# A change to a kernel

A Trainium2 kernel in raw Bass. Each change is traced through the code before it is run; then its result is given, and at the end why.

## The inputs

The reference program's inputs, by name, type and shape:

~~~text
x: float32 [2, 256, 128]
ctx_1024: float32 [2, 512, 128]
mask_BxS2_bk0: bool [2, 512]
L0_attn_Wq: float32 [128, 128]
L0_attn_Wk: float32 [128, 128]
L0_attn_Wv: float32 [128, 128]
L0_attn_Wp: float32 [128, 128]
L0_attn_bp: float32 [128]
L0_attn_conv_w: float32 [128, 3]
L0_attn_conv_b: float32 [128]
L0_xattn_Wq_c: float32 [128, 128]
L0_xattn_bq_c: float32 [128]
L0_xattn_Wk_s: float32 [128, 128]
L0_xattn_bk_s: float32 [128]
L0_xattn_Wv_s: float32 [128, 128]
L0_xattn_bv_s: float32 [128]
L0_xattn_Wq_s: float32 [128, 128]
L0_xattn_bq_s: float32 [128]
L0_xattn_Wk_c: float32 [128, 128]
L0_xattn_bk_c: float32 [128]
L0_xattn_Wv_c: float32 [128, 128]
L0_xattn_bv_c: float32 [128]
L0_xattn_Wg: float32 [128, 256]
L0_xattn_bg: float32 [128]
L0_ffn_gate_w: float32 [64, 128]
L0_ffn_gate_bias: float32 [64]
L0_ffn_eg_w: float32 [64, 64, 128]
L0_ffn_eu_w: float32 [64, 64, 128]
L0_ffn_ed_w: float32 [64, 128, 64]
L0_ffn_sg_w: float32 [128, 128]
L0_ffn_su_w: float32 [128, 128]
L0_ffn_sd_w: float32 [128, 128]
L1_attn_w_q: float32 [128, 16, 64]
L1_attn_w_k: float32 [128, 16, 64]
L1_attn_w_v: float32 [128, 16, 64]
L1_attn_w_o: float32 [128, 16, 64]
L1_xattn_Wq: float32 [128, 128]
L1_xattn_bq: float32 [128]
L1_xattn_Wk: float32 [128, 128]
L1_xattn_bk: float32 [128]
L1_xattn_Wv: float32 [128, 128]
L1_xattn_bv: float32 [128]
L1_xattn_Wo: float32 [128, 128]
L1_xattn_bo: float32 [128]
L1_ffn_router_w: float32 [8, 128]
L1_ffn_w_fc: float32 [8, 128, 512]
L1_ffn_b_fc: float32 [8, 512]
L1_ffn_w_proj: float32 [8, 512, 128]
L1_ffn_b_proj: float32 [8, 128]
~~~

## The kernel

This version passes the check below. Parts that the changes do not touch are left out, as marked.

~~~python
from contextlib import ExitStack
import numpy as np
import concourse.bass as bass
from concourse import mybir
F32 = mybir.dt.float32
F32R = mybir.dt.float32r
U8 = mybir.dt.uint8
ALU = mybir.AluOpType
ACT = mybir.ActivationFunctionType
AX = mybir.AxisListType.X
D = 128
NB = 2
S = 256
SC = 512
T = NB * S
C = NB * SC
TT = T // 128
HD = 8
NH = 16
E0, I0 = 64, 64
G0, TG0, K0 = 8, 4, 6
NP = E0 // 2
KQ = 64
HP = NH // 2
E1, H1, K1 = 8, 512, 2
HC = H1 // 128
NEG = -1.0e30
IDENT = [("ident", D)]
FRONT = [("xT", T), ("WkvT", 2 * D), ("WqT", D)]
LOCAL = [("conv", 4), ("blocks", D), ("heads", NH), ("x_tok", T), ("WpT", D)]
CROSS = [("ctxT", C), ("KsT_w", D), ("QsT_w", D), ("Vs_w", D), ("QcT_w", D), ("KcT_w", D), ("Vc_w", D),
         ("gate_w", 2 * D), ("cols", 5)]
ROUTE = [("gw", E0), ("reset8", TT * G0), ("reset64", TT * E0), ("rw", E1)]
HEADS = [("wo", NH * KQ), ("causal", 128), ("half", 2)]
MASKED = [("Kr_w", 4 * D), ("Qr_w", 4 * D), ("V_w", D), ("O_w", D), ("qb", 4), ("kb", 4), ("sel", 5)]
PACKS = {"ident": IDENT, "front": FRONT, "local": LOCAL, "cross": CROSS, "route": ROUTE, "heads": HEADS, "masked": MASKED}
ROWS = [("bp", D), ("bvs", D), ("bvc", D), ("gbias", E0), ("bv", D), ("bo", D)]
SEL_LO_Q, SEL_LO_K, SEL_MASK, SEL_MAX, SEL_MAXES = range(5)
REPS = 3
HROWS = 32
ROW_MAX, ROW_MASK = REPS * HD, REPS * HD + 1
VW = HD + 1
def width(pack):
    return sum(n for _, n in pack)
def build(nc, packs, rows, bproj, maskin, pairs_w, heads_w, up_w, down_w, out):
    with ExitStack() as ctx:
# ... lines 47 to 53 left out
        def sb(name, shape, dt=F32, stack=ctx):
            return stack.enter_context(nc.sbuf_tensor(name, shape, dt))
        def sem(name):
            return ctx.enter_context(nc.semaphore(name))
        psum = ctx.enter_context(nc.psum_tensor("psum", [128, 8, 512], F32))
# ... lines 59 to 62 left out
        x_tok = sb("x_tok", [128, TT, D])
        res = sb("res", [128, TT, D])
        stats = sb("stats", [128, TT, 6])
        mv = sb("mv", [128, TT, 2])
        vare = sb("vare", [128, TT])
        rstd = sb("rstd", [128, TT])
# ... lines 69 to 71 left out
        xT = sb("xT_f32", [128, T])
        xh = sb("xh", [128, T], F32R)
        xl = sb("xl", [128, T], F32R)
        identr = sb("identr", [128, 128], F32R)
        causr = sb("causr", [128, 128], F32R)
        KX = sb("k4_packed", [128, 4, C], F32R)
# ... lines 78 to 105 left out
        def place(n):
            o = 0
            for name, w in PACKS[n]:
                at[name] = pk[n][:, o:o + w]
                o += w
# ... lines 111 to 113 left out
        for name, w in ROWS:
            at[name] = rowb[:, o:o + w]
            o += w
        ident = at["ident"]
        s_in = {n: sem("in_" + n) for n in [*PACKS, "rows", "bproj", "mask"]}
        s_y = sem("y_summed")
        s_res = sem("residual_biased")
        s_var = sem("variance")
        s_rstd = sem("rstd_powed")
        s_xn = sem("x_tile_normed")
        s_xT = sem("x_transposed")
        s_xh = sem("x_hi")
        s_xl = sem("x_lo")
        s_out = sem("output_stored")
        s_dve = sem("dve_step")
        s_pool = sem("pool_step")
        s_mh = sem("minus_half_set")
        block = ctx.enter_context(nc.Block())
        count = {"dve": 0, "pool": 0}
        def dstep(dve, ins):
            count["dve"] += 1
            ins.then_inc(s_dve, 1)
            dve.wait_ge(s_dve, count["dve"])
        def pstep(pool, ins):
            count["pool"] += 1
            ins.then_inc(s_pool, 1)
            pool.wait_ge(s_pool, count["pool"])
        def tiles(ap, n=TT):
            return ap.rearrange("p (t d) -> p t d", t=n)
        Y = tiles(psum[:, 7, :])
        def norm_vector(dve, n, zz=Y):
            dve.wait_ge(s_y, n + 1)
            for i in range(TT):
                ins = dve.bn_stats(stats[:, i, :], zz[:, i, :])
            dstep(dve, ins)
            for i in range(TT):
                ins = dve.bn_aggr(mv[:, i, :], stats[:, i, :])
            dstep(dve, ins)
            dve.tensor_scalar(vare[:], mv[:, :, 1], 1e-5, None, ALU.add).then_inc(s_var, 1)
            dve.wait_ge(s_rstd, n + 1)
            for i in range(TT):
                dve.tensor_scalar(x_tok[:, i, :], zz[:, i, :], mv[:, i, 0:1], rstd[:, i:i + 1],
                                  ALU.subtract, ALU.mult).then_inc(s_xn, 1)
        def norm_pool(pool, n):
            pool.wait_ge(s_var, n + 1)
            if n == 0:
                pool.wait_ge(s_mh, 1)
            pool.tensor_tensor(rstd[:], vare[:], mhalf[:], ALU.pow).then_inc(s_rstd, 1)
        def norm_tensor(pe, n):
            for i in range(TT):
                pe.wait_ge(s_xn, n * TT + i + 1)
                ins = pe.transpose(psum[:, 6, i * 128:i * 128 + 128], x_tok[:, i, :], ident)
            ins.then_inc(s_xT, 1)
        def norm_scalar(act, n):
            act.wait_ge(s_xT, n + 1)
            act.activation(xT[:] if n == 0 else xh[:], psum[:, 6, :], ACT.Copy).then_inc(s_xh, 1)
        def load_table(act, func):
            act.activation(unused[:], one1[:], func)
        def norm_lo(dve, n):
            dve.wait_ge(s_xh, n + 1)
            dve.tensor_tensor(xl[:], psum[:, 6, :], xh[:].bitcast(F32), ALU.subtract).then_inc(s_xl, 1)
        def residual_first(pe, r):
            pe.matmul(psum[:, 7, :], ident, r.rearrange("p t d -> p (t d)"), start=True, stop=False,
                      skip_group_check=True)
        def three(pe, out_, wh, wl, ah, al, start=True, stop=True, skip=False):
            pe.matmul(out_, wh, ah, start=start, stop=False, skip_group_check=skip)
            pe.matmul(out_, wl, ah, start=False, stop=False, skip_group_check=skip)
            return pe.matmul(out_, wh, al, start=False, stop=stop, skip_group_check=skip)
        def three_early(pe, n, out_, wh, wl):
            pe.wait_ge(s_xh, n + 1)
            pe.matmul(out_, wh, xh[:], start=True, stop=False)
            pe.matmul(out_, wl, xh[:], start=False, stop=False)
            pe.wait_ge(s_xl, n)
            return pe.matmul(out_, wh, xl[:], start=False, stop=True)
        kmin = sb("kmin", [128, TT, D], stack=early)
        kphi = sb("kphi", [128, TT, D], stack=early)
        qmin = sb("qmin", [128, T], stack=early)
        qphi = sb("qphi", [128, T], stack=early)
        v_one = sb("v_one", [128, TT, D + 1], stack=early)
# ... lines 193 to 219 left out
        def context_kq(pe, k):
            w, h = (at["KsT_w"], at["QsT_w"])[k // 2], k % 2
            if k == 0:
                pe.wait_ge(s_in["cross"], 16)
            if k >= 2:
                pe.wait_ge(s_cev, k - 1)
            pe.matmul(psum[:, 4 + k % 2, :], w, at["ctxT"][:, h * 512:h * 512 + 512],
                      start=True, stop=True).then_inc(s_cps, 1)
        def stage0_tensor(pe):
            pe.wait_ge(s_in["front"], 16)
            for a in range(2):
# ... lines 231 to 233 left out
                ins.then_inc(s_kv, 1)
            pe.matmul(psum[:, 0, :], at["WqT"], at["xT"], start=True, stop=True).then_inc(s_q, 1)
            pe.wait_ge(s_phi, 1)
            pe.wait_ge(s_v, 1)
# ... lines 238 to 276 left out
        def mask_rows(dve):
            sel = at["sel"]
            dve.wait_ge(s_in["mask"], 16)
            dve.wait_ge(s_in["masked"], 16)
            dstep(dve, dve.tensor_scalar(km[:], maskb[:], -NEG, NEG, ALU.mult, ALU.add))
            dve.tensor_scalar(kones[:], km[:], sel[:, SEL_MASK:SEL_MASK + 1], sel[:, SEL_MAXES:SEL_MAXES + 1],
                              ALU.mult, ALU.add).then_inc(s_mk, 1)
        def stage0_vector(dve):
            dve.wait_ge(s_kv, 1)
            dve.tensor_scalar(kmin[:], tiles(psum[:, 1, :]), 0.0, None, ALU.min).then_inc(s_km, 1)
            dve.wait_ge(s_ke, 1)
            dve.scalar_tensor_tensor(kphi[:], tiles(psum[:, 1, :]), 0.0, kmin[:], ALU.max, ALU.add).then_inc(s_phi, 1)
            dve.wait_ge(s_q, 1)
            dve.tensor_scalar(qmin[:], psum[:, 0, :], 0.0, None, ALU.min).then_inc(s_km, 1)
            dve.wait_ge(s_ke, 2)
            dve.scalar_tensor_tensor(qphi[:], psum[:, 0, :], 0.0, qmin[:], ALU.max, ALU.add).then_inc(s_phi, 1)
# ... lines 293 to 322 left out
        def stage0_scalar(act):
            act.wait_ge(s_km, 1)
            act.activation(kmin[:], kmin[:], ACT.Exp).then_inc(s_ke, 1)
            act.wait_ge(s_kv, 2)
            act.activation(v_one[:, :, 0:D], tiles(psum[:, 2, :]), ACT.Copy).then_inc(s_v, 1)
            act.wait_ge(s_km, 2)
            act.activation(qmin[:], qmin[:], ACT.Exp).then_inc(s_ke, 1)
# ... lines 330 to 337 left out
        def stage0_pool(pool):
            pool.memset(mhalf[:], -0.5).then_inc(s_mh, 1)
            pool.memset(v_one[:, :, D:D + 1], 1.0).then_inc(s_vone, 1)
            pstep(pool, pool.memset(one1[:], 1.0))
            pool.wait_ge(s_in["ident"], 16)
            pool.tensor_tensor(identr[:], ident, one1[:].broadcast_to([128, 128]), ALU.mult).then_inc(s_ir, 1)
            pool.wait_ge(s_in["local"], 16)
            pool.wait_ge(s_in["rows"], 16)
            pool.tensor_tensor(res[:], tiles(at["x_tok"]),
                               at["bp"].rearrange("p (o d) -> p o d", o=1).broadcast_to([128, TT, D]),
                               ALU.add).then_inc(s_res, 1)
# ... lines 349 to 369 left out
        def k4_tensor(pe, n, bank):
            if n >= 6:
                pe.wait_ge(s_k4a, n - 1)
            c = slice(n % 2 * 512, n % 2 * 512 + 512)
            pe.matmul(psum[:, bank, :], at["Kr_w"][:, n // 2 * D:n // 2 * D + D], at["ctxT"][:, c],
                      start=True, stop=False)
            pe.matmul(psum[:, bank, :], identr[:], kones[:, c], start=False, stop=True).then_inc(s_k4, 1)
        def k4_scalar(act, n, bank):
            act.wait_ge(s_k4, n + 1)
            if n >= 4:
                act.wait_ge(s_k4d, n - 3)
            bias = at["kb"][:, n // 2:n // 2 + 1]
            act.activation(kxf[:, n % 4, :], psum[:, bank, :], ACT.Identity, bias=bias)
            act.activation(kxr[:, n % 4, :], psum[:, bank, :], ACT.Identity, bias=bias).then_inc(s_k4a, 1)
        def k4_pool(pool, n, part):
            if part == 0:
                pool.wait_ge(s_k4a, n + 1)
                pstep(pool, pool.tensor_tensor(
                    kxr[:, n % 4, :].bitcast(F32), kxr[:, n % 4, :].bitcast(F32),
                    at["sel"][:, SEL_LO_K:SEL_LO_K + 1].broadcast_to([128, 512]), ALU.mult))
            else:
                pool.tensor_tensor(KX[:, n // 2, n % 2 * 512:n % 2 * 512 + 512], kxr[:, n % 4, :].bitcast(F32),
                                   kxf[:, n % 4, :], ALU.add).then_inc(s_k4d, 1)
        def v4_tensor(pe):
            for i in range(C // 128):
                ins = pe.matmul(psum[:, (4, 6)[i // 4], i % 4 * 128:i % 4 * 128 + 128],
                                at["ctxT"][:, i * 128:i * 128 + 128], at["V_w"], start=True, stop=True)
                if i % 4 == 3:
                    ins.then_inc(s_v4, 1)
        def v4_scalar(act):
            for a in range(2):
                act.wait_ge(s_v4, a + 1)
                act.activation(vf[:, 4 * a:4 * a + 4, :, :],
                               psum[:, (4, 6)[a], :].rearrange("p (t h d) -> p t h d", t=4, h=NH),
                               ACT.Copy).then_inc(s_v4a, 1)
        def v4_pool(pool):
            pool.wait_ge(s_v4a, 2)
            pool.tensor_tensor(Vx[:, :, :, 0:HD], vf,
                               at["bv"].rearrange("p (o h d) -> p o h d", o=1, h=NH).broadcast_to([128, 8, NH, HD]),
                               ALU.add).then_inc(s_vp, 1)
# ... lines 410 to 443 left out
        s_o2c = sem("context_attended_copied")
        s_g = sem("gate_summed")
        s_gt = sem("gate_tanh")
        s_mix = sem("gated")
        s_hbg = sem("half_gate_bias")
        BK2 = [0, 1, 7, 2]
        def s2_at(k):
            return psum[:, BK2[k // 2], k % 2 * S:k % 2 * S + S]
        def stage1_tensor(pe):
            pe.wait_ge(s_xh, 1)
            pe.matmul(psum[:, 0, :], at["QcT_w"], xT[:], start=True, stop=True).then_inc(s_p1, 1)
            pe.matmul(psum[:, 1, :], at["KcT_w"], xT[:], start=True, stop=True).then_inc(s_p1, 1)
            pe.wait_ge(s_p1c, 1)
            pe.wait_ge(s_cev, 4)
            pe.wait_ge(s_cvd, 1)
            for i in range(TT):
                pe.matmul(psum[:, 3 + i, :], QcT[:, i * 128:i * 128 + 128], KsT[:, i // 2 * SC:i // 2 * SC + SC],
                          start=True, stop=True).then_inc(s_s1, 1)
            for i in range(TT):
                ins = pe.matmul(psum[:, 2, i * 128:i * 128 + 128], xT[:, i * 128:i * 128 + 128], at["Vc_w"],
                                start=True, stop=True)
            ins.then_inc(s_p1, 1)
# ... lines 466 to 515 left out
        def stage1_scalar(act):
# ... lines 517 to 528 left out
            for b in range(NB):
                act.wait_ge(s_t1, b + 1)
                act.activation(P1T[:, b, :, :].rearrange("p (a j) s -> p a (j s)", a=2),
                               psum[:, 3 + 2 * b:5 + 2 * b, :], ACT.Copy).then_inc(s_t1c, 1)
            stage2_early_scalar(act)
            act.wait_ge(s_o1, 1)
            act.activation(c2s[:], psum[:, 3, :], ACT.Copy).then_inc(s_o1c, 1)
            act.wait_ge(s_o2, 1)
            act.activation(s2c[:], psum[:, 4, :], ACT.Copy).then_inc(s_o2c, 1)
            act.wait_ge(s_g, 1)
            act.wait_ge(s_hbg, 1)
            act.activation(gth[:], psum[:, 6, :], ACT.Tanh, bias=hbg[:, 0:1], scale=0.5).then_inc(s_gt, 1)
            for n in range(2, 4):
                k4_scalar(act, n, n - 2)
            norm_scalar(act, 1)
        def stage1_vector(dve):
            dve.tensor_scalar(hbg[:], at["cols"][:, 4:5], 0.5, None, ALU.mult).then_inc(s_hbg, 1)
            for i in range(TT):
                dve.wait_ge(s_s1, i + 1)
                dstep(dve, dve.tensor_reduce(mx1[:, i:i + 1], psum[:, 3 + i, :], AX, ALU.max))
                dve.tensor_scalar(mx1[:, i:i + 1], mx1[:, i:i + 1], -SCALE1, None, ALU.mult).then_inc(s_m1, 1)
            dve.wait_ge(s_p1, 3)
            dve.tensor_tensor(Vc[:], tiles(psum[:, 2, :]),
                              at["bvc"].rearrange("p (o d) -> p o d", o=1).broadcast_to([128, TT, D]),
                              ALU.add).then_inc(s_p1v, 1)
            for k in range(4):
                dve.wait_ge(s_s2, k + 1)
                m = mx2[:, 2 * k:2 * k + 2]
                dstep(dve, dve.tensor_reduce(m, psum[:, BK2[k], :].rearrange("p (a s) -> p a s", a=2), AX, ALU.max))
                dve.tensor_scalar(m, m, -SCALE1, None, ALU.mult).then_inc(s_m2, 1)
            dve.wait_ge(s_e1, TT)
            dstep(dve, dve.reciprocal(sm1[:], sm1[:]))
            for i in range(TT):
                dve.tensor_scalar(P1[:, i, :], P1[:, i, :], sm1[:, i:i + 1], None, ALU.mult).then_inc(s_n1, 1)
            dve.wait_ge(s_e2, 8)
            dstep(dve, dve.reciprocal(sm2[:], sm2[:]))
# ... lines 565 to 581 left out
        def stage1_pool(pool):
            constants_pool(pool)
            norm_pool(pool, 1)
# ... lines 585 to 614 left out
        LOOPS = (NP - 4) // 4
        def bc(ap, n):
            return ap.rearrange("p (a o) -> p a o", o=1).broadcast_to([128, ap.shape[1], n])
# ... lines 618 to 633 left out
        def normalised(dve, v, chosen, n, eps, done):
            c_ = comb[:].rearrange("p t e -> p (t e)")[:, 0:TT * n].rearrange("p (t e) -> p t e", t=TT)
            dstep(dve, dve.tensor_tensor(c_, v, chosen, ALU.mult))
            dstep(dve, dve.tensor_reduce(wsum[:], c_, AX, ALU.add))
            if eps:
                dstep(dve, dve.tensor_scalar(wsum[:], wsum[:], eps, None, ALU.add))
            dstep(dve, dve.reciprocal(wsum[:], wsum[:]))
            dve.tensor_tensor(c_, c_, bc(wsum[:], n), ALU.mult).then_inc(done, 1)
        def load_pair(sp, p, slot):
            sp.dma_start(raw[:, slot, :], pairs_w[p + 1, :, :]).then_inc(s_gu[slot], 16)
        def stage2_sync(sp):
            for p in range(-1, 3):
                load_pair(sp, p, p % 4)
            with sp.Fori(0, LOOPS) as it:
                for j in range(4):
                    sp.wait_ge(s_wlo, it * 4 + j + 1)
                    load_pair(sp, it * 4 + j + 3, (j + 3) % 4)
            sp.wait_ge(s_wlo, NP - 3)
            load_pair(sp, NP - 1, (NP - 1) % 4)
        def constants_pool(pool):
            pool.wait_ge(s_in["route"], 16)
            pstep(pool, pool.tensor_copy(gwh[:], at["gw"]))
            pool.tensor_tensor(gwl[:], at["gw"], gwh[:].bitcast(F32), ALU.subtract)
            pstep(pool, pool.tensor_copy(rwh[:], at["rw"]))
            pool.tensor_tensor(rwl[:], at["rw"], rwh[:].bitcast(F32), ALU.subtract)
            pool.wait_ge(s_in["heads"], 16)
            pool.tensor_copy(causr[:], at["causal"]).then_inc(s_const, 1)
        def pair_lo(pool, p, slot):
            pool.wait_ge(s_whi, p + 2)
            pool.tensor_tensor(wlo[:, slot, :], raw[:, slot, 0:384], whi[:, slot, 0:384].bitcast(F32),
                               ALU.subtract).then_inc(s_wlo, 1)
        def stage2_pool(pool):
            for p in range(-1, 2):
# ... lines 667 to 685 left out
        def pair_h_hi(act, p, par):
            act.wait_ge(s_h, p + 2)
            act.activation(hhi[:, par, :], hh[:, par, :], ACT.Copy).then_inc(s_hhi, 1)
        def pair_hi(act, slot, turn):
            act.wait_ge(s_gu[slot], turn * 16 + 16)
            act.activation(whi[:, slot, :], raw[:, slot, :], ACT.Copy).then_inc(s_whi, 1)
        def pair_silu(act, p, par):
            act.wait_ge(s_pg, p + 2)
            act.wait_ge(s_h1, p)
            act.activation(sg[:, par, :], psum[:, par, :], ACT.Silu).then_inc(s_silu, 1)
        def stage2_early_scalar(act):
            for p in range(-1, 2):
                pair_hi(act, p % 4, 0)
        def stage2_scalar(act):
            act.wait_ge(s_lg, 1)
            act.activation(score[:], psum[:, 5, 0:TT * E0].rearrange("p (t e) -> p t e", t=TT), ACT.Tanh,
                           scale=0.5).then_inc(s_th, 1)
            act.wait_ge(s_pg, 1)
            act.activation(sg[:, 1, :], psum[:, 1, :], ACT.Silu).then_inc(s_silu, 1)
# ... lines 705 to 709 left out
            act.wait_ge(s_cT, 1)
            act.activation(combT[:], psum[:, 6, :], ACT.Copy).then_inc(s_combT, 1)
            pair_h_hi(act, -1, 1)
            with act.Fori(0, LOOPS) as it:
# ... lines 714 to 725 left out
            act.wait_ge(s_d, NP + 1)
            act.activation(moeT[:], psum[:, 6, :], ACT.Copy).then_inc(s_mT, 1)
            norm_scalar(act, 2)
        def pair_h1(dve, p, par):
            dve.wait_ge(s_silu, p + 2)
            dve.wait_ge(s_pu, p + 2)
            dve.tensor_tensor(h1[:, par, :], psum[:, 2 + par, :], sg[:, par, :], ALU.mult).then_inc(s_h1, 1)
        def pair_h(dve, p, par):
            dve.wait_ge(s_pc, p + 1)
            dve.wait_ge(s_h1, p + 2)
            if not isinstance(p, int) or p > 0:
                dve.wait_ge(s_hhi, p)
            dve.tensor_tensor(hh[:, par, :], psum[:, 4 + par, :], h1[:, par, :], ALU.mult).then_inc(s_h, 1)
        def pair_h_lo(dve, p, par):
            dve.wait_ge(s_hhi, p + 2)
            dve.tensor_tensor(hlo[:, par, :], hh[:, par, :], hhi[:, par, :].bitcast(F32), ALU.subtract).then_inc(s_hlo, 1)
        def stage2_vector(dve):
            dve.wait_ge(s_th, 1)
# ... lines 744 to 755 left out
            dstep(dve, dve.tensor_copy(combhl[:, :, 0:E0].bitcast(F32R), comb[:]))
            dve.tensor_tensor(combhl[:, :, E0:2 * E0], comb[:], combhl[:, :, 0:E0], ALU.subtract).then_inc(s_comb, 1)
            pair_h1(dve, -1, 1)
            dve.wait_ge(s_h1, 1)
# ... lines 760 to 775 left out
        def pair_gate_up(pe, p, slot, par):
            pe.wait_ge(s_wlo, p + 2)
            if not isinstance(p, int) or p > 0:
                pe.wait_ge(s_h1, p)
            three(pe, psum[:, par, :], whi[:, slot, 0:128], wlo[:, slot, 0:128], xh[:], xl[:]).then_inc(s_pg, 1)
            three(pe, psum[:, 2 + par, :], whi[:, slot, 128:256], wlo[:, slot, 128:256], xh[:], xl[:]).then_inc(s_pu, 1)
        def pair_spread(pe, p, slot, par):
            if not isinstance(p, int) or p > 1:
                pe.wait_ge(s_h, p)
            pe.matmul(psum[:, 4 + par, :], whi[:, slot, 384:512], combT[:], start=True, stop=True).then_inc(s_pc, 1)
        def pair_down(pe, p, slot, par, first=False, last=False):
            pe.wait_ge(s_hlo, p + 2)
            three(pe, psum[:, 6, :], whi[:, slot, 256:384], wlo[:, slot, 256:384], hhi[:, par, :], hlo[:, par, :],
                  start=first, stop=last, skip=True).then_inc(s_d, 1)
        def stage2_tensor(pe):
            pe.wait_ge(s_xh, 2)
            pe.wait_ge(s_const, 1)
            for i in range(TT):
                t, o_ = slice(i * 128, i * 128 + 128), psum[:, 5, i * E0:i * E0 + E0]
                pe.matmul(o_, xh[:, t], gwh[:], start=True, stop=False)
                pe.matmul(o_, xh[:, t], gwl[:], start=False, stop=False)
                pe.wait_ge(s_xl, 1)
                ins = pe.matmul(o_, xl[:, t], gwh[:], start=False, stop=True)
            ins.then_inc(s_lg, 1)
            pair_gate_up(pe, -1, 3, 1)
            pair_gate_up(pe, 0, 0, 0)
            v4_tensor(pe)
            pe.wait_ge(s_v4a, 1)
            k4_tensor(pe, 4, 4)
            pe.wait_ge(s_v4a, 2)
            k4_tensor(pe, 5, 6)
            k4_tensor(pe, 6, 4)
            k4_tensor(pe, 7, 6)
            residual_first(pe, x_tok[:])
            pe.wait_ge(s_k4a, 8)
            pe.wait_ge(s_comb, 1)
            for i in range(TT):
                ins = pe.transpose(psum[:, 6, i * 128:i * 128 + 128], combhl[:, i, :], ident)
            ins.then_inc(s_cT, 1)
            pair_gate_up(pe, 1, 1, 1)
            pe.wait_ge(s_combT, 1)
            pair_spread(pe, 0, 0, 0)
            pair_down(pe, -1, 3, 1, first=True)
            pair_spread(pe, 1, 1, 1)
            with pe.Fori(0, LOOPS) as it:
                for j in range(4):
                    pair_gate_up(pe, it * 4 + j + 2, (j + 2) % 4, j % 2)
                    pair_down(pe, it * 4 + j, j, j % 2)
                    pair_spread(pe, it * 4 + j + 2, (j + 2) % 4, j % 2)
            for p in range(NP - 4, NP):
                if p + 2 < NP:
                    pair_gate_up(pe, p + 2, (p + 2) % 4, p % 2)
                pair_down(pe, p, p % 4, p % 2, last=p == NP - 1)
                if p + 2 < NP:
                    pair_spread(pe, p + 2, (p + 2) % 4, p % 2)
            pe.wait_ge(s_mT, 1)
            for i in range(TT):
                ins = pe.matmul(Y[:, i, :], moeT[:, i * 128:i * 128 + 128], ident, start=False, stop=True,
                                skip_group_check=True)
            ins.then_inc(s_y, 1)
            norm_tensor(pe, 2)
        UN = 2 * HP
# ... lines 838 to 840 left out
        QS = sb("q_heads_scaled", [128, HP, T], stack=late)
        KS = sb("k_heads", [128, HP, T], stack=late)
        VS = sb("v_heads", [128, TT, HP, 128], stack=late)
        PP = sb("probs", [128, 3, 2, 384], stack=late)
        PT = sb("probs_T", [128, 2, 2, 384], stack=late)
# ... lines 846 to 865 left out
        heads_o = at["wo"].rearrange("p (n w) -> p n w", n=HP)
        FIRST = [j for p in range(4) for j in (("q", p), ("k", p))] + [("v", i) for i in range(TT)]
        FIRST += [j for p in range(4, HP) for j in (("q", p), ("k", p))]
        PROJ = FIRST + [("v", TT + i) for i in range(TT)]
        PBANK = [j % 6 for j in range(len(FIRST))] + [4, 5, 6, 4]
        by_act = [kind == "q" or (kind == "v" and n in (0, 2)) for kind, n in PROJ]
        def copied(j):
            return (s_ja, sum(by_act[:j + 1])) if by_act[j] else (s_jd, j + 1 - sum(by_act[:j + 1]))
        def stage3_sync(sp):
            sp.wait_ge(s_xn, 2 * TT)
            sp.wait_ge(s_k4d, 8)
            for p in range(HP):
                sp.dma_start(wsr[:, p, :], heads_w[p, :, :]).then_inc(s_wsr[p], 16)
        def head_split(pool, p):
            pool.wait_ge(s_wsr[p], 16)
            pstep(pool, pool.tensor_copy(wsh[:, p, :], wsr[:, p, :]))
            pool.tensor_tensor(wsl[:, p, :], wsr[:, p, :], wsh[:, p, :].bitcast(F32), ALU.subtract).then_inc(s_ws, 1)
        def head_norm(pool, u):
            w = u % 3
            pool.wait_ge(s_rs, u + 1)
            pool.tensor_tensor(PP[:, w, :, 0:256], PP[:, w, :, 0:256], bc(rsum[:, u % 2, 0:2], 256), ALU.mult)
            pool.tensor_tensor(PP[:, w, :, 256:384], PP[:, w, :, 256:384], bc(rsum[:, u % 2, 2:4], 128),
                               ALU.mult).then_inc(s_nr, 1)
        def stage3_early_pool(pool):
            for p in range(5):
                head_split(pool, p)
        def stage3_pool(pool):
            for p in range(5, HP):
                head_split(pool, p)
            for u in range(UN):
                head_norm(pool, u)
                if u == 4:
                    q4_weights_hi(pool)
                if u == 6:
                    q4_weights_lo(pool)
                if u == 8:
                    pool.memset(mxt[:], 0.0).then_inc(s_mz, 1)
            norm_pool(pool, 3)
        def head_project(pe, j):
# ... lines 905 to 910 left out
            if kind == "v":
                t, h = slice(n % TT * 128, n % TT * 128 + 128), n // TT * 4
                pe.wait_ge(s_ws, h + 4)
                if PBANK[j] == 6:
                    pe.wait_ge(s_xl, 2)
                wh, wl = wsh[:, h:h + 4, 256:384], wsl[:, h:h + 4, 256:384]
                pe.matmul(o_, xh[:, t], wh, start=True, stop=False)
                pe.matmul(o_, xh[:, t], wl, start=False, stop=False)
                pe.matmul(o_, xl[:, t], wh, start=False, stop=True).then_inc(s_jp, 1)
            else:
                w = slice(0, 128) if kind == "q" else slice(128, 256)
# ... lines 922 to 924 left out
                else:
                    three(pe, o_, wsh[:, n, w], wsl[:, n, w], xh[:], xl[:]).then_inc(s_jp, 1)
        def head_scores(pe, u):
            p, b, k = u // 2, u % 2, u % 2 * 2
# ... lines 929 to 976 left out
        def head_output(pe, u):
            p, b = u // 2, u % 2
            pe.wait_ge(s_ot, u + 1)
            for i in range(2):
                ins = pe.matmul(Y[:, 2 * b + i, :], OTs[:, u % 2, i * 128:i * 128 + 128], heads_o[:, p, :],
                                start=False, stop=p == HP - 1, skip_group_check=True)
            ins.then_inc(s_op if u < UN - 1 else s_y, 1)
        def stage3_tensor(pe):
            for j in range(len(FIRST)):
# ... lines 986 to 1016 left out
        def stage3_scalar(act):
            load_table(act, ACT.Exp)
            for j, (kind, n) in enumerate(PROJ):
                if by_act[j]:
                    act.wait_ge(s_jp, j + 1)
                    if kind == "q":
                        act.activation(QS[:, n, :], psum[:, PBANK[j], :], ACT.Copy, scale=SCALE3).then_inc(s_ja, 1)
                    else:
                        act.activation(VS[:, n % TT, n // TT * 4:n // TT * 4 + 4, :],
                                       psum[:, PBANK[j], :].rearrange("p (a d) -> p a d", a=4),
                                       ACT.Copy).then_inc(s_ja, 1)
            for u in range(UN):
                head_exps(act, u)
            norm_scalar(act, 3)
        def head_copy(dve, j):
            kind, n = PROJ[j]
            dve.wait_ge(s_jp, j + 1)
            if kind == "k":
                dve.tensor_copy(KS[:, n, :], psum[:, PBANK[j], :]).then_inc(s_jd, 1)
            else:
                dve.tensor_copy(VS[:, n % TT, n // TT * 4:n // TT * 4 + 4, :],
                                psum[:, PBANK[j], :].rearrange("p (a d) -> p a d", a=4)).then_inc(s_jd, 1)
        def head_max(dve, u):
            k = u % 2 * 2
            dve.wait_ge(s_S, u + 1)
            if u >= 2:
                dve.wait_ge(s_ex, u - 1)
            dve.tensor_reduce(nmx[:, u % 2, 0:2], psum[:, k:k + 2, 0:256], AX, ALU.max, negate=True)
            dve.tensor_reduce(nmx[:, u % 2, 2:4], psum[:, k:k + 2, 256:384], AX, ALU.max, negate=True).then_inc(s_mx, 1)
        def head_inverse(dve, u):
            dve.wait_ge(s_ex, u + 1)
            if u >= 2:
                dve.wait_ge(s_nr, u - 1)
            dve.reciprocal(rsum[:, u % 2, :], sums[:, u % 2, :]).then_inc(s_rs, 1)
        def head_turn_copy(dve, u):
            dve.wait_ge(s_pt, u + 1)
            if u >= 2:
                dve.wait_ge(s_pv, u - 1)
            dve.tensor_copy(PT[:, u % 2, :, :], psum[:, 4:6, 0:384]).then_inc(s_ptc, 1)
        def head_out_copy(dve, u):
            dve.wait_ge(s_pv, u + 1)
            if u >= 2:
                dve.wait_ge(s_op, u - 1)
            dve.tensor_copy(OTs[:, u % 2, :], psum[:, 6, 0:256]).then_inc(s_ot, 1)
# ... lines 1061 to 1081 left out
        STEPS = 2 * 4
        QBANK = (7, 4, 5, 6)
        KBANK = (4, 5, 7)
# ... lines 1085 to 1098 left out
        s_xo = sem("attended4_normed")
        s_x4t = sem("attended4_turned")
        s_x4c = sem("attended4_turned_copied")
        O4 = tiles(psum[:, 2, :]).rearrange("p t (h w) -> p t h w", h=4)
        def q4_weights_hi(pool):
            pstep(pool, pool.tensor_copy(Qrh[:], at["Qr_w"]))
        def q4_weights_lo(pool):
            pool.tensor_tensor(Qrl[:], at["Qr_w"], Qrh[:].bitcast(F32), ALU.subtract).then_inc(s_qw, 1)
        def stage4_pool(pool):
            pool.wait_ge(s_xn, 4 * TT)
            pool.tensor_tensor(res[:], x_tok[:],
                               at["bo"].rearrange("p (o d) -> p o d", o=1).broadcast_to([128, TT, D]),
                               ALU.add).then_inc(s_res, 1)
            norm_pool(pool, 4)
        def q4_project(pe, t):
            w = slice(t * D, t * D + D)
            three(pe, psum[:, QBANK[t], :], Qrh[:, w], Qrl[:, w], xh[:], xl[:]).then_inc(s_qp, 1)
        def q4_scores(pe, m):
            t, b, i, pair = m // 8, m // 4 % 2, m // 2 % 2, 1 - m % 2
# ... lines 1118 to 1149 left out
        def q4_turn(pe, s):
            pe.wait_ge(s_xm, min(4 * s + 5, 4 * STEPS) if s else 4)
            for i in range(2):
                ins = pe.transpose(psum[:, 0 if s else 7, i * 128:i * 128 + 128], mxt[:, s % 2, i, :], ident)
            ins.then_inc(s_xt, 1)
# ... lines 1155 to 1184 left out
        def v4_turn(pe, t):
            pe.wait_ge(s_xc, t + 1)
            pe.wait_ge(s_xm, min(8 * t + 18, 4 * STEPS))
            if t:
                pe.wait_ge(s_xo, t)
            for i in range(TT):
                ins = pe.transpose(psum[:, 2, i * 128:i * 128 + 128], OS[:, i * 128:i * 128 + 128], ident)
            ins.then_inc(s_xr, 1)
# ... lines 1193 to 1234 left out
        def stage4_scalar(act):
            act.wait_ge(s_in["masked"], 16)
            def q_copy(t):
                act.wait_ge(s_qp, t + 1)
                b = at["qb"][:, t:t + 1]
                act.activation(xq[t], psum[:, QBANK[t], :], ACT.Identity, bias=b)
                act.activation(rq[:, t, :], psum[:, QBANK[t], :], ACT.Identity, bias=b).then_inc(s_qe, 1)
            def o_copy(t):
                act.wait_ge(s_xp, 4 * t + 4)
                act.activation(OS[:], psum[:, 6, :], ACT.Copy).then_inc(s_xc, 1)
            for t in range(4):
                q_copy(t)
            for n in range(8 * STEPS):
                act.wait_ge(s_ST, n + 1)
                if n >= PS4:
                    act.wait_ge(s_xp, (n - PS4) // 4 + 1)
                act.activation(P4[:, n % PS4, :], psum[:, KBANK[n % 3], :], ACT.Exp, scale=SCALE4).then_inc(s_xe, 1)
                if n % 16 == 3 and n > 16:
                    o_copy(n // 16 - 1)
            o_copy(3)
            act.wait_ge(s_x4t, 1)
            act.activation(aT4[:], psum[:, 0, :], ACT.Copy).then_inc(s_x4c, 1)
            norm_scalar(act, 4)
        def stage4_vector(dve):
            dve.wait_ge(s_mz, 1)
            def q_split(t):
                dve.wait_ge(s_qe, t + 1)
                dve.scalar_tensor_tensor(Yq[:, t, :], rq[:, t, :].bitcast(F32), at["sel"][:, SEL_LO_Q:SEL_LO_Q + 1],
                                         xq[t], ALU.mult, ALU.add).then_inc(s_qy, 1)
            def maxima(m):
                s, i, pair = m // 4, m // 2 % 2, 1 - m % 2
                dve.wait_ge(s_xs, m + 1)
                if s >= 2 and m % 4 == 0:
                    dve.wait_ge(s_xt, s - 1)
                rows = mxt[:, s % 2, i, :].rearrange("p (h r) -> p h r", h=4)
                dve.tensor_reduce(rows[:, 2 * pair:2 * pair + 2, ROW_MAX], psum[:, 2 * (m % 2):2 * (m % 2) + 2, :], AX,
                                  ALU.max).then_inc(s_xm, 1)
            def put_max(s):
                dve.wait_ge(s_xt, s + 1)
                if s == 0:
                    dve.wait_ge(s_qy, 1)
                t, q = s // 2, slice(s % 2 * S, s % 2 * S + S)
                dve.scalar_tensor_tensor(Qx[:, t, q], psum[:, 0 if s else 7, 0:S], at["sel"][:, SEL_MAX:SEL_MAX + 1],
                                         Yq[:, t, q].bitcast(F32), ALU.mult, ALU.add).then_inc(s_xq, 1)
            def norm_heads(t):
                dve.wait_ge(s_xr, t + 1)
                dstep(dve, dve.reciprocal(rs4[:], O4[:, :, :, HD]))
                dve.tensor_tensor(att4[:, :, t * 32:t * 32 + 32].rearrange("p t (h d) -> p t h d", h=4),
                                  O4[:, :, :, 0:HD],
                                  rs4[:].rearrange("p t (h o) -> p t h o", o=1).broadcast_to([128, TT, 4, HD]),
                                  ALU.mult).then_inc(s_xo, 1)
# ... lines 1286 to 1311 left out
        OS = sb("attended4_T_raw", [128, T], stack=late6)
# ... lines 1313 to 1336 left out
        s_fc = sem("expert_hidden_chunk_summed")
        s_ge = sem("expert_hidden_chunk_gelu")
        s_pj = sem("expert_output")
        s_ac = sem("expert_added")
        def load_up(sp, e, slot):
            sp.dma_start(upr[:, slot, :], up_w[e, :, :]).then_inc(s_up[slot], 16)
        def load_down(sp, e, slot):
            sp.dma_start(dnr[:, slot, :], down_w[e, :, :]).then_inc(s_dn[slot], 16)
        def stage5_sync(sp):
            sp.wait_ge(s_xn, 4 * TT)
            for e in range(2):
                load_up(sp, e, e)
                load_down(sp, e, e)
            with sp.Fori(0, E1 // 2 - 1) as it:
                for j in range(2):
                    sp.wait_ge(s_fb, it * 2 + j + 1)
                    load_up(sp, it * 2 + j + 2, j)
                    sp.wait_ge(s_pj, it * 2 + j + 1)
                    load_down(sp, it * 2 + j + 2, j)
        def expert_split(pool, e, par, turn):
            pool.wait_ge(s_up[par], turn * 16 + 16)
            pool.tensor_tensor(fch[:, par, :], upr[:, par, 0:H1], one1[:].broadcast_to([128, H1]),
                               ALU.mult).then_inc(s_fh, 1)
            pool.wait_ge(s_fh, e + 1)
            pool.tensor_tensor(fcl[:, par, :], upr[:, par, 0:H1], fch[:, par, :].bitcast(F32),
                               ALU.subtract).then_inc(s_fl, 1)
            pool.tensor_tensor(fcb[:, par, :], upr[:, par, H1:H1 + HC], one1[:].broadcast_to([128, HC]),
                               ALU.mult).then_inc(s_fb, 1)
        def stage5_pool(pool):
            expert_split(pool, 0, 0, 0)
            expert_split(pool, 1, 1, 0)
            with pool.Fori(0, E1 // 2 - 1) as it:
                for j in range(2):
                    pool.wait_ge(s_ge, it * 8 + j * 4 + 4)
                    expert_split(pool, it * 2 + j + 2, j, it + 1)
            norm_pool(pool, 5)
        def expert_up(pe, e, par, first=False):
            pe.wait_ge(s_fl, e + 1)
            for c in range(HC):
                if not first:
                    pe.wait_ge(s_ge, (e - 1) * 4 + c + 1)
                w = slice(c * 128, c * 128 + 128)
                three(pe, psum[:, c, :], fch[:, par, w], fcl[:, par, w], xh[:], xl[:]).then_inc(s_fc, 1)
        def expert_down(pe, e, par, turn):
            pe.wait_ge(s_dn[par], turn * 16 + 16)
            pe.wait_ge(s_ge, e * 4 + 4)
            pe.wait_ge(s_ac, e if isinstance(e, int) else e + 1)
            for i in range(TT):
                for c in range(HC):
                    ins = pe.matmul(psum[:, 4 + par, i * 128:i * 128 + 128], hT[:, par, c, i * 128:i * 128 + 128],
                                    dnr[:, par, c * D:c * D + D], start=c == 0, stop=c == HC - 1)
            ins.then_inc(s_pj, 1)
        def stage5_tensor(pe):
            pe.wait_ge(s_xh, 5)
            pe.wait_ge(s_xl, 4)
            for i in range(TT):
                t = slice(i * 128, i * 128 + 128)
                ins = three(pe, psum[:, 5, i * E1:i * E1 + E1], xh[:, t], xl[:, t], rwh[:], rwl[:])
            ins.then_inc(s_l5, 1)
            expert_up(pe, 0, 0, first=True)
            with pe.Fori(0, E1 // 2 - 1) as it:
                for j in range(2):
                    expert_up(pe, it * 2 + j + 1, 1 - j)
                    expert_down(pe, it * 2 + j, j, it)
            pe.wait_ge(s_c5, 1)
            for i in range(TT):
                ins = pe.transpose(psum[0:E1, 6, i * 128:i * 128 + 128], comb5[:, i, :], ident)
            ins.then_inc(s_c5t, 1)
            expert_up(pe, E1 - 1, 1)
            expert_down(pe, E1 - 2, 0, E1 // 2 - 1)
            pe.wait_ge(s_c5c, 1)
            pe.wait_ge(s_in["bproj"], 16)
            for i in range(TT):
                ins = pe.matmul(Y[:, i, :], cT5[:, i * 128:i * 128 + 128], bpj[:], start=True, stop=True)
            ins.then_inc(s_y, 1)
            expert_down(pe, E1 - 1, 1, E1 // 2 - 1)
        def expert_gelu(act, e, par):
            act.wait_ge(s_fb, e + 1)
            for c in range(HC):
                act.wait_ge(s_fc, e * 4 + c + 1)
                act.activation(hT[:, par, c, :], psum[:, c, :], ACT.Gelu_apprx_tanh,
                               bias=fcb[:, par, c:c + 1]).then_inc(s_ge, 1)
        def stage5_scalar(act):
            act.wait_ge(s_d5, 1)
            act.activation(p5[:], p5[:], ACT.Exp).then_inc(s_e5, 1)
            load_table(act, ACT.Gelu_apprx_tanh)
            expert_gelu(act, 0, 0)
            with act.Fori(0, E1 // 2 - 1) as it:
                for j in range(2):
                    expert_gelu(act, it * 2 + j + 1, 1 - j)
            act.wait_ge(s_c5t, 1)
            act.activation(cT5[:], psum[0:E1, 6, :], ACT.Copy).then_inc(s_c5c, 1)
            expert_gelu(act, E1 - 1, 1)
        def expert_add(dve, e, par):
            dve.wait_ge(s_ac, e + 1)
            dve.wait_ge(s_pj, e + 1)
            for i in range(TT):
                ins = dve.scalar_tensor_tensor(acc[:, i, :], psum[:, 4 + par, i * 128:i * 128 + 128],
                                               comb5e[:, i, e, :], acc[:, i, :], ALU.mult, ALU.add)
            ins.then_inc(s_ac, 1)
        comb5 = comb[:].rearrange("p t e -> p (t e)")[:, 0:TT * E1].rearrange("p (t e) -> p t e", t=TT)
        comb5e = comb[:].rearrange("p t e -> p (t e)")[:, 0:TT * E1].rearrange("p (t e o) -> p t e o", t=TT, o=1)
        def stage5_vector(dve):
            lg = psum[:, 5, 0:TT * E1].rearrange("p (t e) -> p t e", t=TT)
            dve.wait_ge(s_l5, 1)
            dstep(dve, dve.tensor_reduce(mx5[:], lg, AX, ALU.max))
            dve.tensor_tensor(p5[:], lg, bc(mx5[:], E1), ALU.subtract).then_inc(s_d5, 1)
            dve.tensor_copy(acc[:], x_tok[:]).then_inc(s_ac, 1)
            dve.wait_ge(s_e5, 1)
            dstep(dve, dve.tensor_reduce(mx5[:], p5[:], AX, ALU.add))
# ... lines 1447 to 1465 left out
        def _(sp):
            for n in ("front", "ident", "local"):
                sp.dma_start(pk[n][:], packs[n]).then_inc(s_in[n], 16)
            sp.dma_start(rowb[:], rows.broadcast_to([128, width(ROWS)])).then_inc(s_in["rows"], 16)
            sp.dma_start(maskb[:], maskin.broadcast_to([128, C])).then_inc(s_in["mask"], 16)
            sp.dma_start(bpj[:], bproj).then_inc(s_in["bproj"], 16)
            for n in ("cross", "masked", "route", "heads"):
                sp.dma_start(pk[n][:], packs[n]).then_inc(s_in[n], 16)
            stage2_sync(sp)
            stage3_sync(sp)
            stage5_sync(sp)
            for i in range(0, TT, 2):
                sp.wait_ge(s_xn, (6 - 1) * TT + i + 2)
                sp.dma_start(out[:, i:i + 2, :], x_tok[:, i:i + 2, :]).then_inc(s_out, 16)
            sp.wait_ge(s_out, 32)
        @block.tensor
        def _(pe):
            stage0_tensor(pe)
            stage1_tensor(pe)
            stage2_tensor(pe)
            stage3_tensor(pe)
            stage4_tensor(pe)
            stage5_tensor(pe)
        @block.vector
        def _(dve):
            stage0_vector(dve)
            stage1_vector(dve)
            stage2_vector(dve)
            stage3_vector(dve)
            stage4_vector(dve)
            stage5_vector(dve)
        @block.scalar
        def _(act):
            stage0_scalar(act)
            stage1_scalar(act)
            stage2_scalar(act)
            stage3_scalar(act)
            stage4_scalar(act)
            stage5_scalar(act)
        @block.gpsimd
        def _(pool):
            stage0_pool(pool)
            stage1_pool(pool)
            stage2_pool(pool)
            stage3_pool(pool)
            stage4_pool(pool)
            stage5_pool(pool)
def kernel(**inputs):
# ... lines 1514 to 1517 left out
    def col(v):
        return v.reshape(-1, 1)
    def tok(v):
        return v.reshape(-1, 128, v.shape[-1]).transpose(1, 0, 2).reshape(128, -1)
# ... lines 1522 to 1533 left out
    def packed_heads(w):
        w4 = np.zeros((4, 4, HROWS // HD, HD, w.shape[-1]), f)
        w4[:, :, :REPS] = w.reshape(4, 4, 1, HD, -1)
        return w4.reshape(4, 128, -1)
    def packed_w(w):
        return packed_heads(w).transpose(2, 0, 1).reshape(128, -1)
    def packed_b(b):
        return packed_heads(b.reshape(D, 1))[:, :, 0].T
# ... lines 1542 to 1581 left out
    aps = {n: nc.dram_tensor(n, a.shape, mybir.dt.from_np(a.dtype), kind="ExternalInput").ap()
           for n, a in arrays.items()}
    out = nc.dram_tensor("out", (T, D), F32, kind="ExternalOutput").ap()
# ... lines 1585 to 1590 left out
~~~

## The check

Each version is built for the chip and then run in the instruction-level simulator with its race detector on. The run must end, and the outputs must be finite and agree with the reference within bounds. A version can fail by a data race, a semaphore race, a deadlock, NaN or inf, wrong values, a read of memory that it has not written, or a refusal by the build. The simulator fills memory that was never written with NaN and refuses most reads of bytes that still belong to an earlier tile.

## Change 1, to the kernel above

~~~diff
--- before.py
+++ after.py
@@ -128,6 +128,8 @@
         s_dve = sem("dve_step")
         s_pool = sem("pool_step")
         s_mh = sem("minus_half_set")
+        s_nm = sem("x_less_mean")
+        s_xa = sem("x_tile_normed_act")
         block = ctx.enter_context(nc.Block())
         count = {"dve": 0, "pool": 0}
         def dstep(dve, ins):
@@ -141,6 +143,7 @@
         def tiles(ap, n=TT):
             return ap.rearrange("p (t d) -> p t d", t=n)
         Y = tiles(psum[:, 7, :])
+        XB = (0, 2, 5, 0, 0)
         def norm_vector(dve, n, zz=Y):
             dve.wait_ge(s_y, n + 1)
             for i in range(TT):
@@ -150,10 +153,11 @@
                 ins = dve.bn_aggr(mv[:, i, :], stats[:, i, :])
             dstep(dve, ins)
             dve.tensor_scalar(vare[:], mv[:, :, 1], 1e-5, None, ALU.add).then_inc(s_var, 1)
+            dve.tensor_tensor(x_tok[:], zz, mv[:, :, 0:1].broadcast_to([128, TT, D]), ALU.subtract).then_inc(s_nm, 1)
+            dve.wait_ge(s_nm, n + 1)
             dve.wait_ge(s_rstd, n + 1)
-            for i in range(TT):
-                dve.tensor_scalar(x_tok[:, i, :], zz[:, i, :], mv[:, i, 0:1], rstd[:, i:i + 1],
-                                  ALU.subtract, ALU.mult).then_inc(s_xn, 1)
+            for i in (0, 2):
+                dve.tensor_scalar(x_tok[:, i, :], x_tok[:, i, :], rstd[:, i:i + 1], None, ALU.mult).then_inc(s_xn, 1)
         def norm_pool(pool, n):
             pool.wait_ge(s_var, n + 1)
             if n == 0:
@@ -161,17 +165,29 @@
             pool.tensor_tensor(rstd[:], vare[:], mhalf[:], ALU.pow).then_inc(s_rstd, 1)
         def norm_tensor(pe, n):
             for i in range(TT):
-                pe.wait_ge(s_xn, n * TT + i + 1)
-                ins = pe.transpose(psum[:, 6, i * 128:i * 128 + 128], x_tok[:, i, :], ident)
-            ins.then_inc(s_xT, 1)
+                pe.wait_ge(s_xa if i % 2 else s_xn, n * 2 + i // 2 + 1)
+                ins = pe.transpose(psum[:, (6, XB[n])[i // 2], i * 128:i * 128 + 128], x_tok[:, i, :], ident)
+                if i % 2:
+                    ins.then_inc(s_xT, 1)
+        def norm_tiles(act, n):
+            act.wait_ge(s_nm, n + 1)
+            act.wait_ge(s_rstd, n + 1)
+            for i in (1, 3):
+                act.activation(x_tok[:, i, :], x_tok[:, i, :], ACT.Copy, scale=rstd[:, i:i + 1]).then_inc(s_xa, 1)
         def norm_scalar(act, n):
-            act.wait_ge(s_xT, n + 1)
-            act.activation(xT[:] if n == 0 else xh[:], psum[:, 6, :], ACT.Copy).then_inc(s_xh, 1)
+            norm_tiles(act, n)
+            for h in range(2):
+                act.wait_ge(s_xT, 2 * n + h + 1)
+                c = slice(h * 256, h * 256 + 256)
+                act.activation(xT[:, c] if n == 0 else xh[:, c], psum[:, (6, XB[n])[h], c], ACT.Copy).then_inc(s_xh, 1)
         def load_table(act, func):
             act.activation(unused[:], one1[:], func)
         def norm_lo(dve, n):
-            dve.wait_ge(s_xh, n + 1)
-            dve.tensor_tensor(xl[:], psum[:, 6, :], xh[:].bitcast(F32), ALU.subtract).then_inc(s_xl, 1)
+            for h in range(2):
+                dve.wait_ge(s_xh, 2 * n + h + 1)
+                c = slice(h * 256, h * 256 + 256)
+                ins = dve.tensor_tensor(xl[:, c], psum[:, (6, XB[n])[h], c], xh[:, c].bitcast(F32), ALU.subtract)
+            ins.then_inc(s_xl, 1)
         def residual_first(pe, r):
             pe.matmul(psum[:, 7, :], ident, r.rearrange("p t d -> p (t d)"), start=True, stop=False,
                       skip_group_check=True)
@@ -180,7 +196,7 @@
             pe.matmul(out_, wl, ah, start=False, stop=False, skip_group_check=skip)
             return pe.matmul(out_, wh, al, start=False, stop=stop, skip_group_check=skip)
         def three_early(pe, n, out_, wh, wl):
-            pe.wait_ge(s_xh, n + 1)
+            pe.wait_ge(s_xh, 2 * n + 2)
             pe.matmul(out_, wh, xh[:], start=True, stop=False)
             pe.matmul(out_, wl, xh[:], start=False, stop=False)
             pe.wait_ge(s_xl, n)
@@ -450,7 +466,7 @@
         def s2_at(k):
             return psum[:, BK2[k // 2], k % 2 * S:k % 2 * S + S]
         def stage1_tensor(pe):
-            pe.wait_ge(s_xh, 1)
+            pe.wait_ge(s_xh, 2)
             pe.matmul(psum[:, 0, :], at["QcT_w"], xT[:], start=True, stop=True).then_inc(s_p1, 1)
             pe.matmul(psum[:, 1, :], at["KcT_w"], xT[:], start=True, stop=True).then_inc(s_p1, 1)
             pe.wait_ge(s_p1c, 1)
@@ -788,7 +804,7 @@
             three(pe, psum[:, 6, :], whi[:, slot, 256:384], wlo[:, slot, 256:384], hhi[:, par, :], hlo[:, par, :],
                   start=first, stop=last, skip=True).then_inc(s_d, 1)
         def stage2_tensor(pe):
-            pe.wait_ge(s_xh, 2)
+            pe.wait_ge(s_xh, 4)
             pe.wait_ge(s_const, 1)
             for i in range(TT):
                 t, o_ = slice(i * 128, i * 128 + 128), psum[:, 5, i * E0:i * E0 + E0]
@@ -872,7 +888,8 @@
         def copied(j):
             return (s_ja, sum(by_act[:j + 1])) if by_act[j] else (s_jd, j + 1 - sum(by_act[:j + 1]))
         def stage3_sync(sp):
-            sp.wait_ge(s_xn, 2 * TT)
+            sp.wait_ge(s_xn, 2 * 2)
+            sp.wait_ge(s_xa, 2 * 2)
             sp.wait_ge(s_k4d, 8)
             for p in range(HP):
                 sp.dma_start(wsr[:, p, :], heads_w[p, :, :]).then_inc(s_wsr[p], 16)
@@ -1105,7 +1122,8 @@
         def q4_weights_lo(pool):
             pool.tensor_tensor(Qrl[:], at["Qr_w"], Qrh[:].bitcast(F32), ALU.subtract).then_inc(s_qw, 1)
         def stage4_pool(pool):
-            pool.wait_ge(s_xn, 4 * TT)
+            pool.wait_ge(s_xn, 4 * 2)
+            pool.wait_ge(s_xa, 4 * 2)
             pool.tensor_tensor(res[:], x_tok[:],
                                at["bo"].rearrange("p (o d) -> p o d", o=1).broadcast_to([128, TT, D]),
                                ALU.add).then_inc(s_res, 1)
@@ -1343,7 +1361,8 @@
         def load_down(sp, e, slot):
             sp.dma_start(dnr[:, slot, :], down_w[e, :, :]).then_inc(s_dn[slot], 16)
         def stage5_sync(sp):
-            sp.wait_ge(s_xn, 4 * TT)
+            sp.wait_ge(s_xn, 4 * 2)
+            sp.wait_ge(s_xa, 4 * 2)
             for e in range(2):
                 load_up(sp, e, e)
                 load_down(sp, e, e)
@@ -1387,7 +1406,7 @@
                                     dnr[:, par, c * D:c * D + D], start=c == 0, stop=c == HC - 1)
             ins.then_inc(s_pj, 1)
         def stage5_tensor(pe):
-            pe.wait_ge(s_xh, 5)
+            pe.wait_ge(s_xh, 10)
             pe.wait_ge(s_xl, 4)
             for i in range(TT):
                 t = slice(i * 128, i * 128 + 128)
@@ -1427,6 +1446,7 @@
             act.wait_ge(s_c5t, 1)
             act.activation(cT5[:], psum[0:E1, 6, :], ACT.Copy).then_inc(s_c5c, 1)
             expert_gelu(act, E1 - 1, 1)
+            norm_tiles(act, 5)
         def expert_add(dve, e, par):
             dve.wait_ge(s_ac, e + 1)
             dve.wait_ge(s_pj, e + 1)
@@ -1475,7 +1495,8 @@
             stage3_sync(sp)
             stage5_sync(sp)
             for i in range(0, TT, 2):
-                sp.wait_ge(s_xn, (6 - 1) * TT + i + 2)
+                sp.wait_ge(s_xn, (6 - 1) * 2 + i // 2 + 1)
+                sp.wait_ge(s_xa, (6 - 1) * 2 + i // 2 + 1)
                 sp.dma_start(out[:, i:i + 2, :], x_tok[:, i:i + 2, :]).then_inc(s_out, 16)
             sp.wait_ge(s_out, 32)
         @block.tensor
~~~

### Trace

1. The hunks in order.
 - New semaphores `s_nm` and `s_xa`.
 - `XB = (0, 2, 5, 0, 0)` names a second PSUM bank per norm.
 - `norm_vector`: a whole-tile subtract into `x_tok` (`s_nm`), then only tiles 0 and 2 scaled in place (`s_xn`, now 2 per norm).
 - `norm_tensor`: tiles 0, 1 go to bank 6, tiles 2, 3 to bank `XB[n]`; `s_xT` rises by 2 per norm.
 - `norm_tiles`: ACT scales tiles 1 and 3 (`s_xa`).
 - `norm_scalar` and `norm_lo`: two halves each; `s_xh` rises by 2 per norm, `s_xl` by 1.
 - Rescaled waits: `three_early`, stages 1, 2 and 5 tensor, stages 3 and 5 sync, stage 4 pool, the output DMAs. `norm_tiles(act, 5)` is added.

2. Operands. `mv[:, :, 0:1]` is [128, 4, 1], broadcast to [128, 4, 128]. `zz` is PSUM bank 7 for `Y`, and the broadcast is SBUF, so there is one PSUM tensor input. An SBUF `zz` would give two inputs of full 128-partition tiles starting in quadrant 0. `tensor_scalar` takes a per-partition `rstd[:, i:i + 1]`, as before. The ACT Copy takes a [128, 1] fp32 scale; the Trainium skill states that ACTIVATE accepts scale as a per-partition pointer and that copy is in every table set. Legal by the printed facts.

3. DVE order inside `norm_vector`. `bn_aggr` closes with `dstep`, so `mv` is complete before the subtract. Does the in-place scaling read a half-written `x_tok`? The line `dve.wait_ge(s_nm, n + 1)` stands between, with one increment per norm: n=0 needs 1, n=5 needs 6. The `s_rstd` wait follows. No gap remains.

4. ACT half. `norm_tiles` waits `s_nm >= n + 1` and `s_rstd >= n + 1`, so both the subtract and the pool `pow` have completed. DVE touches tiles 0, 2 and ACT tiles 1, 3, disjoint bytes.

5. Counts for `norm_tensor`. n=0: tile 0 `s_xn` 1, tile 1 `s_xa` 1, tile 2 `s_xn` 2, tile 3 `s_xa` 2. n=2: 5, 5, 6, 6. n=4: 9, 9, 10, 10. Each counter has a single incrementing engine. `s_xT` rises after tiles 1 and 3, to 2n+1 and 2n+2, matching `2 * n + h + 1` in `norm_scalar`. Norm 5 has no transpose and needs no `XB[5]`.

6. Half widths. h=0 reads columns 0..255 of bank 6 (tiles 0, 1); h=1 reads 256..511 of `XB[n]`, where i=2, 3 wrote columns 256..511. Indices agree.

7. Can two engines meet in one bank? PE writes bank `XB[n]` while ACT reads bank 6, after `s_xT` 2n+1. DVE reads bank 6 after `s_xh` 2n+1, while ACT reads `XB[n]`. DVE reads `XB[n]` only after `s_xh` 2n+2. No shared bank.

8. n=0, bank 0. It held the query projection, read by DVE for `qmin` and `qphi` before the norm in DVE order. Its next printed user, `psum[:, 0, :]` with `QcT_w`, follows `pe.wait_ge(s_xh, 2)`, when ACT has copied both halves. No `xl` is due here: the n=0 output goes to `xT`, and `s_xl` counts begin with n=1.

9. n=1, bank 2. Earlier uses include `Vc` (DVE) and the fourth `BK2` score bank. Both are stage-1 inputs to the sum that raises `s_y`; middle lines are left out. Afterwards `pair_gate_up(pe, 0, 0, 0)` writes `psum[:, 2 + 0, :]`. Does that overrun DVE reading the high half? `stage2_tensor` waits `s_xh` 4 and, in the logits loop, `s_xl` 1, raised after the second subtract. The logits use bank 5, so even the early matmuls are clear.

10. n=2, bank 5. Its last user is `pair_h` for par 1, p=31, read by DVE; `hlo`, the down matmul, `s_d`, `moeT` and `s_y` all follow. In stage 3, `PBANK[5]` is bank 5. Job 0 writes bank 0; the branch in lines 922 to 924 is not printed. Any `three` there uses all of `xl`, and `three_early(pe, 2, ...)` waits `s_xl` 2. On PE, in order, that protects bank 5 if job 0 is the early one.

11. n=3 and n=4, bank 0. For n=3 the head scores there have been consumed by `head_max` and `head_exps`, ahead of `s_y`. Stage 4 starts with `QBANK[0]` = 7; bank 0 scores come after query projections, which need `xl`. For n=4, ACT copies bank 0 to `aT4`, and `s_x4c` lets the sum go on before the transposes. `expert_up(pe, 0, 0, first=True)` writes bank 0 without `s_ge`, but stage 5 first waits `s_xh` 10 and `s_xl` 4, the fourth `norm_lo` (n=4). Closed.

12. `x_tok` is rewritten earlier, before `rstd` arrives. Who may still read it? `residual_first(pe, x_tok[:])` precedes the matmul raising `s_y` on PE, whose matmuls complete in order. The stage 4 pool read waits `s_xn` 8 and `s_xa` 8, then raises `s_res` for the residual path. `dve.tensor_copy(acc[:], x_tok[:])` follows `s_l5`, raised after PE waited on both counters for n=4. The next `rstd` write waits for `s_var`, downstream of ACT's use.

13. Sync. Before n=2's end, `2 * 2` on both counters equals the old `2 * TT`; stages 4 and 5 use 8 and 8. The output DMA for i=0 waits 11 and 11 (tiles 0, 1), for i=2 12 and 12. Correct.

14. Deadlock through the new PE-on-ACT dependence. In stage 1, ACT runs `k4_scalar(act, 2, 0)` and `(3, 1)` before `norm_scalar(act, 1)`. The transposes now need `s_xa` from that norm, so `k4_tensor` 2 and 3 must come before `norm_tensor(pe, 1)` on PE. Those PE lines are left out, as is the ACT order around norm 0. In stages 2, 3, 4 and 5 ACT's preceding work is upstream of `s_y`; for norm 5 it is `expert_gelu(7)`, which feeds the last experts. No printed cycle.

15. Arithmetic: subtract then multiply in fp32, as before, now with fp32 storage between.

16. Weighing. No printed line yields a fault. The riskiest new access is DVE reading the second bank in `norm_lo`, closed by PE's `s_xl` waits before reuse (1 in stage 2, 4 in stage 5). The remaining doubt is the unprinted PE order in step 14. The forecast is a pass.

Verdict before the run: it passes the check (chance of passing: 80 in 100).

### Result

The version passed the check.

## Why change 1 passed

A near version failed with a data race:

~~~text
PsumBankConflict: PSUM bank conflict (core 0): Activation READ(psum) and the earlier PE WRITE(psum) both use PSUM bank 6, partitions 0-31, and nothing orders them: the earlier instruction is PE instruction #46 and engine Activation is only synchronized with PE instructions through #44.
Prior Instruction I-246 :  PE Matmult wait:S[x_tile_normed_act]>=2 out=[dt.float32@psum_set+3456:[[4096, 128], [1, 128]]] in=[dt.float32@pk_ident_set:[[128, 128], [1, 128]], dt.float32@x_tok_set+384:[[512, 128], [1, 128]]] start_tensor_calc=True stop_tensor_calc=True is_transpose=True tile_size=(128, 128) tile_position=(0, 0)  update:S[x_transposed]++1
[cut]
~~~

From that version to this one:

~~~diff
--- before.py
+++ after.py
@@ -144,4 +144,5 @@
             return ap.rearrange("p (t d) -> p t d", t=n)
         Y = tiles(psum[:, 7, :])
+        XB = (0, 2, 5, 0, 0)
         def norm_vector(dve, n, zz=Y):
             dve.wait_ge(s_y, n + 1)
@@ -166,5 +167,5 @@
             for i in range(TT):
                 pe.wait_ge(s_xa if i % 2 else s_xn, n * 2 + i // 2 + 1)
-                ins = pe.transpose(psum[:, 6, i * 128:i * 128 + 128], x_tok[:, i, :], ident)
+                ins = pe.transpose(psum[:, (6, XB[n])[i // 2], i * 128:i * 128 + 128], x_tok[:, i, :], ident)
                 if i % 2:
                     ins.then_inc(s_xT, 1)
@@ -179,5 +180,5 @@
                 act.wait_ge(s_xT, 2 * n + h + 1)
                 c = slice(h * 256, h * 256 + 256)
-                act.activation(xT[:, c] if n == 0 else xh[:, c], psum[:, 6, c], ACT.Copy).then_inc(s_xh, 1)
+                act.activation(xT[:, c] if n == 0 else xh[:, c], psum[:, (6, XB[n])[h], c], ACT.Copy).then_inc(s_xh, 1)
         def load_table(act, func):
             act.activation(unused[:], one1[:], func)
@@ -186,5 +187,5 @@
                 dve.wait_ge(s_xh, 2 * n + h + 1)
                 c = slice(h * 256, h * 256 + 256)
-                ins = dve.tensor_tensor(xl[:, c], psum[:, 6, c], xh[:, c].bitcast(F32), ALU.subtract)
+                ins = dve.tensor_tensor(xl[:, c], psum[:, (6, XB[n])[h], c], xh[:, c].bitcast(F32), ALU.subtract)
             ins.then_inc(s_xl, 1)
         def residual_first(pe, r):
~~~

The risky place is the split of each norm into halves. `norm_tensor` raises `s_xT` after tile 1, so ACT may start copying the first half while PE still transposes tiles 2 and 3.

What keeps it right is `(6, XB[n])[i // 2]`: tiles 0 and 1 go to bank 6, tiles 2 and 3 to bank 0, 2 or 5. `norm_scalar` and `norm_lo` read with the same index. Once ACT has seen `2 * n + 1`, the remaining transposes of that norm do not touch bank 6.

The near version put all four tiles in bank 6. The message shows it: offset 3456 is 6 × 512 + 384, the tile 3 transpose, instruction #46, waiting `s_xa` 2. Activation was synchronized only through #44, likely tile 1's transpose, and its read of bank 6 was unordered with #46. Disjoint columns did not help.

The deciding rule stands in the message and in the Trainium skill's PSUM page: two engines may not be in one bank and quadrant together. In the kernel before the change ACT waited for all four transposes, so sharing bank 6 was safe.

Reuse of the second banks is guarded by PE waits, for example `s_xl` 1 in `stage2_tensor` ahead of the `psum[:, 2 + par, :]` write, and `s_xl` 4 in `stage5_tensor` ahead of bank 0.

The trace in hindsight. The forecast was right. Step 7 decided it: PE writes bank `XB[n]` while ACT reads bank 6, and DVE reads each half only after ACT's copy of that half. The near version's message bears on exactly that pairing. One sentence of step 14 is false for norm 5: in `stage5_tensor` PE raises `s_y` before `expert_down(pe, E1 - 1, 1, E1 // 2 - 1)`, so `expert_gelu(act, E1 - 1, 1)` is not upstream of `s_y`. This does no harm, because in the printed code that GELU waits only on `s_fb` and `s_fc`, which do not depend on norm 5, so no cycle arises. Steps 9, 10 and 11 rested partly on left-out lines: the end of stage 1, the branch around `three_early`, the head scores and the order in stage 4. Step 14 left open the PE order before `norm_tensor(pe, 1)` and the ACT order around norm 0. The simulator pass settles those for the simulated build; the chip was not run.

To carry over. When one wait over a whole PSUM bank is split so that a reader starts on a part, check that the part still being written lies in another bank (or quadrant), then find the wait that guards each newly borrowed bank before its next writer.
